# A change to a kernel

A Trainium2 kernel in raw Bass. Each change is traced through the code before it is run; then its result is given, and at the end why.

## The inputs

The reference program's inputs, by name, type and shape:

~~~text
L0_attn_a_x: float32 [4, 512, 128]
L0_attn_a_W: float32 [400, 128]
L0_attn_b_Wi: float32 [128, 128]
L0_attn_b_Wf: float32 [128, 128]
L0_attn_b_Wg: float32 [128, 128]
L0_attn_b_conv_i: float32 [128, 4]
L0_attn_b_conv_f: float32 [128, 4]
L0_attn_b_g_norm_weight: float32 [128]
L0_attn_b_Wo: float32 [128, 128]
L0_ffn_gate_w: float32 [8, 128]
L0_ffn_expert_bias: float32 [8]
L0_ffn_w1: float32 [8, 128, 352]
L0_ffn_w2: float32 [8, 352, 128]
L0_ffn_w3: float32 [8, 128, 352]
~~~

## The kernel

This version passes the check below. Parts that the changes do not touch are left out, as marked.

~~~python
from contextlib import ExitStack
import concourse.bass as bass
from concourse import mybir
F32 = mybir.dt.float32
BF16 = mybir.dt.bfloat16
I32 = mybir.dt.int32
U32 = mybir.dt.uint32
ALU = mybir.AluOpType
ACT = mybir.ActivationFunctionType
AX = mybir.AxisListType
ADD, SUB, MUL = ALU.add, ALU.subtract, ALU.mult
P = 128
B, T, C = 4, 512, 128
NT = B * T // P
# ... lines 15 to 17 left out
GH = 4
NG = H // GH
GROUPS = B * NG
NE, HID = 8, 352
HC = [(0, 128), (128, 128), (256, 96)]
HP = P * len(HC)
TOPK = 2
HT = NT // 2
JOBS = 23
# ... lines 27 to 43 left out
def block_at(r, i, j):
    if i == j:
        return PLAN.index(("diag", r)), P * j
    if j == 1:
        return PLAN.index(("mid", r - r % 2)), 256 * (r % 2) + P * (i - 2)
    u = PLAN.index(("far", r))
    return (u, P * (i - 1)) if j == 0 else (u, 384)
def build(nc, x, W, Wi, Wf, Wg, conv_i, conv_f, gnw, Wo, gate_w, ebias, w1, w2, w3, out):
    x_rows = x.rearrange("b (t p) c -> p (b t) c", p=P)
    out_rows = out.rearrange("b (t p) c -> p (b t) c", p=P)
    xs_d = [nc.dram_tensor(f"scaled_rows{m}", [HT * TOPK * P, C], F32, kind="Internal").ap() for m in range(4)]
    parts_d = nc.dram_tensor("parts", [2, 2, H, 5, HS, T], BF16, kind="Internal").ap()
    gates_d = nc.dram_tensor("gates", [B, 2, 3, H, T], BF16, kind="Internal").ap()
    yr_d = [nc.dram_tensor(f"token_out{m}", [(HT * TOPK + JOBS) * P, C], F32, kind="Internal").ap() for m in range(4)]
    with ExitStack() as ctx:
# ... lines 59 to 62 left out
        ps = ctx.enter_context(nc.psum_tensor("ps", [P, 8, 512], F32))
# ... lines 64 to 67 left out
        trib = sb("trib", [P, P], BF16)
        onesb = sb("onesb", [P, P], BF16)
        negmask = sb("negmask", [P, TB, P], BF16)
        iom8 = sb("iom8", [P, NE])
        iojob = sb("iojob", [P, JOBS])
        io128 = sb("io128", [P, HT])
        carry1 = sb("carry1", [P, NE, HT])
# ... lines 75 to 80 left out
        ebt = sb("ebt", [P, NE])
        WT = sb("WT", [P, 3 * C + H])
        gwT = sb("gwT", [P, NE])
        xt = sb("xt", [P, NT, C])
        xh = sb("xh", [P, NT, C])
        xT = sb("xT", [P, NT * P])
        xs = xT[:, :].rearrange("p (i k c) -> p i k c", i=HT, k=TOPK)
# ... lines 88 to 94 left out
        s_x = [sem(f"s_x{b}") for b in range(B)]
# ... lines 96 to 109 left out
        def link(ins, who="dve"):
            count[who] += 1
            engine, done = own[who]
            ins.then_inc(done, 1)
            engine.wait_ge(done, count[who])
# ... lines 115 to 117 left out
        def norm_number(n, b):
            return b if n == 0 else B + NORMS.index((n, b))
# ... lines 120 to 141 left out
        def norm_moments(n, b):
# ... lines 143 to 148 left out
            v.tensor_scalar(lnv[:, batch(b)], mv[:, batch(b), 1], LN_EPS, None, ADD).then_inc(s_var, 1)
# ... lines 150 to 179 left out
        def turn_scalar(n, b, bank):
# ... lines 181 to 185 left out
            a.activation(xT[:, 512 * b:512 * b + 512], ps[:, bank, :], ACT.Copy).then_inc(s_xT, 1)
        def hf_of(b):
            return b // 2
        L8 = sb("L8", [P, HT, NE])
        V8 = sb("V8", [P, HT, NE])
        Q8 = sb("Q8", [P, HT, NE])
        oh = sb("oh", [P, TOPK, HT, NE])
# ... lines 193 to 195 left out
        chosen = sb("chosen", [P, HT, NE], BF16)
        totE = sb("totE", [P, NE, HT])
        cumE = sb("cumE", [P, NE, HT])
        base = sb("base", [P, HT, NE])
        tiles = sb("tiles", [P, NE])
        ends = sb("ends", [P, NE])
        first = sb("first", [P, NE])
        cmp16 = sb("cmp16", [P, NE, HT])
        cmpj = sb("cmpj", [P, JOBS, NE])
        Q16 = sb("Q16", [P, TOPK, HT, NE])
# ... lines 206 to 211 left out
        injobid = sb("injobid", [P, TOPK * HT, 2, JOBS], BF16)
        idf = sb("idf", [P, JOBS])
        padf = sb("padf", [P, JOBS])
        idh = sb("idh", [P, JOBS])
# ... lines 216 to 219 left out
        room = sb("room", [P, (2 * B + B) * T])
        qk = room[:, 0:2 * B * T].rearrange("p (n b t) -> p n b t", n=2, b=B)
        gk = room[0:3 * H, 2 * B * T:3 * B * T].bitcast(BF16).rearrange("r (b n t) -> r b n t", b=B, n=2)
        w13 = room[:, 0:NE * 2 * HID].rearrange("p (e m h) -> p e m h", e=NE, m=2)
# ... lines 224 to 226 left out
        inlane = rest[:, :, :].rearrange("p n t -> p (n t)").bitcast(BF16).rearrange("p (r l) -> p r l", r=TOPK * HT)
# ... lines 228 to 235 left out
        def key_rows_pool(odd):
            g = nc.gpsimd
            if not odd:
                g.wait_ge(s_std, B)
# ... lines 240 to 244 left out
            g.wait_ge(s_vzp, B)
# ... lines 246 to 252 left out
        w2s = room2[:, 0:NE * len(HC) * C].rearrange("p (e k c) -> p e k c", e=NE, k=len(HC))
# ... lines 254 to 260 left out
        mx = asb("mx", [P, B, 2])
        mxa = asb("mxa", [P, B, 2])
        most = asb("most", [4, 3])
        mostd = asb("mostd", [4, 3, 4])
        fs = asb("fs", [P, B])
        feps = asb("feps", [P, B])
# ... lines 267 to 270 left out
        Gt = asb("Gt", [P, B, TB, H])
        Ct = asb("Ct", [P, B, TB, H])
        dec = asb("dec", [P, B, NOFF, H])
        rowf = asb("rowf", [P, B, TB, H])
# ... lines 275 to 278 left out
        gwr = A[0:NE, 0, 4 * C:5 * C]
# ... lines 280 to 306 left out
        s_part = sem("s_part")
# ... lines 308 to 326 left out
        s_OT = sem("s_OT")
        s_Y = sem("s_Y")
        s_xa = sem("s_xa")
        BK_S, BK_D, BK_OFF, BK_DIA, BK_T = 0, 4, 5, 6, 7
        GATE_UNITS = ((0,), (1, 2, 3))
        BOUND_UNITS = ((0,), (1,), (2, 3))
# ... lines 333 to 342 left out
        PARTS = 8
        STORES = 16 * 8
        def proj_sync():
            sp = nc.sync
            for b in range(B):
# ... lines 348 to 353 left out
        def fill_sync():
# ... lines 355 to 362 left out
            sp.dma_start(gates, bc(onesb[0:6, :].unsqueeze(1), [6, gates.shape[1], P])).then_inc(s_fill, 16)
# ... lines 364 to 384 left out
        def store_piece_sync(b, which, k):
            nc.sync.dma_start(parts_d[b % 2, which, :, k, :, :], part[:, b % 2, which, k % 3, :]).then_inc(s_store, 16)
        def store_sync(b, which):
            for k in range((3, 5)[which]):
                store_piece_sync(b, which, k)
        def rows_of_sync(b, slot, which, first, n, done):
            sp = nc.sync
            src = parts_d[b % 2, which, first:first + n]
            at = first % 8
            for k in range(3):
                to = (QS, KS)[which][24 * k:24 * k + 24, slot, at:at + n, :]
                pieces = src[:, 0:3] if which == 0 else src[:, k:k + 3]
                sp.dma_start(to, pieces.rearrange("h k d t -> (k d) h t")).then_inc(done, 16)
        def first_stack_sync():
            sp = nc.sync
            sp.wait_ge(s_part, 1)
            store_piece_sync(0, 1, 0)
            store_piece_sync(0, 1, 3)
            sp.wait_ge(s_part, 3)
            store_piece_sync(0, 1, 1)
            store_piece_sync(0, 1, 4)
            sp.wait_ge(s_part, 4)
            store_piece_sync(0, 1, 2)
            sp.wait_ge(s_part, 5)
# ... lines 409 to 412 left out
            sp.wait_ge(s_part, 7)
            store_piece_sync(0, 0, 1)
            sp.wait_ge(s_part, PARTS)
# ... lines 416 to 425 left out
        def stack_sync(n):
            sp, b, half, slot = nc.sync, n // 2, n % 2, n % 2
            if half == 0:
                sp.wait_ge(s_part, PARTS * (b + 1))
# ... lines 430 to 448 left out
        def const_pool():
# ... lines 450 to 460 left out
            g.memset(onesb[:, :], 1.0).then_inc(s_const, 1)
# ... lines 462 to 469 left out
            for b in range(1, B):
                norm_root(0, b)
            key_rows_pool(False)
            part1(trib, 1.0)
            triangle(trib, ALU.is_ge, 0.0, -1, [[1, P]], -1)
            g.iota(iom8[:, :], [[1, NE]], base=-8, channel_multiplier=0, allow_small_or_imprecise_dtypes=True).then_inc(s_const, 1)
# ... lines 476 to 499 left out
        def weights_tensor():
# ... lines 501 to 506 left out
            pe.transpose(ps[:, 7, 3 * P + H:3 * P + H + NE], gwr[:, :], ident[0:NE, 0:NE]).then_inc(s_wT, 1)
# ... lines 508 to 511 left out
        def queries_keys_tensor(b):
# ... lines 513 to 516 left out
            for at, n in enumerate((1, 0)):
                if b:
                    pe.wait_ge(s_qk, 2 * b - 1 + at)
                pe.matmul(ps[:, 2 + n, :], WT[:, C * n:C * n + C], xT[:, T * b:T * b + T],
                          start=True, stop=True).then_inc(s_qkp, 1)
        def values_tensor(b):
# ... lines 523 to 525 left out
            for t in range(TB):
                i = TB * b + t
                ins = pe.matmul(ps[:, 4 + t // 2, 256 * (t % 2):256 * (t % 2) + C + H], xT[:, P * i:P * i + P],
# ... lines 529 to 556 left out
        def proj_scalar(b):
            a = nc.scalar
            if b == 0:
                a.wait_ge(s_wT, 1)
                a.activation(WT[:, :], ps[:, 7, 0:3 * C + H], ACT.Copy).then_inc(s_wTc, 1)
                a.activation(gwT[:, :], ps[:, 7, 3 * C + H:3 * C + H + NE], ACT.Copy).then_inc(s_wTc, 1)
# ... lines 563 to 595 left out
        def gate_totals_vector(u):
# ... lines 597 to 603 left out
            for i in range(2, TB):
                link(v.tensor_tensor(Ct[:, bs, i, :], Ct[:, bs, i - 1, :], whole[:, :, i - 1], ADD))
            v.tensor_tensor(Gt[:, bs, 1:TB, :], Ct[:, bs, 1:TB, :], own[:, :, 1:TB], ADD).then_inc(s_gt, 1)
# ... lines 607 to 643 left out
        def bound_scale_vector(u):
            v = nc.vector
            first, last = BOUND_UNITS[u][0], BOUND_UNITS[u][-1] + 1
            n = 2 * (last - first)
            v.wait_ge(s_mxa, u + 1)
            own, both = fs[:, first:last], mxa[:, first:last, :]
# ... lines 650 to 654 left out
            v.tensor_scalar(feps[:, first:last], own, LOG_EPS, None, MUL).then_inc(s_fs, 1)
        def first_parts_vector(b, n, steps=range(4)):
            v = nc.vector
            pt = part[:, b]
            done = PARTS * b + (0 if n else 4)
            scale = fs[:, b:b + 1]
            for step in steps:
                if step:
                    v.wait_ge(s_part, done + step)
                if step == 0 and n == 1:
                    ins = v.tensor_copy(pt[:, 1, 0, :], qk[:, 1, b, :])
                elif step == 0:
                    ins = v.tensor_scalar(pt[:, 0, 0, :], qk[:, 0, b, :], scale, None, MUL)
                elif step == 1 and n == 1:
                    ins = v.tensor_tensor(rest[:, 1, :], qk[:, 1, b, :], pt[:, 1, 0, :], SUB)
                elif step == 1:
                    ins = v.scalar_tensor_tensor(rest[:, 0, :], qk[:, 0, b, :], scale, pt[:, 0, 0, :], MUL, SUB)
                elif step == 2:
                    ins = v.tensor_copy(pt[:, n, 1, :], rest[:, n, :])
                else:
                    ins = v.tensor_tensor(pt[:, n, 2, :], rest[:, n, :], pt[:, n, 1, :], SUB)
                ins.then_inc(s_part, 1)
        def parts_vector(b, step):
            v = nc.vector
            pt = part[:, b % 2]
# ... lines 680 to 686 stand in the diff
                    ins = v.tensor_tensor(rest[:, 1, :], qk[:, 1, b, :], pt[:, 1, 0, :], SUB)
                ins.then_inc(s_part, 1)
            else:
                v.wait_ge(s_part, done + 6)
                v.tensor_tensor(pt[:, n, 2, :], rest[:, n, :], pt[:, n, 1, :], SUB).then_inc(s_part, 1)
        def parts_scalar(b, step):
            a = nc.scalar
            n, k = (step - 1) % 2, step // 5
            if step == 1:
                a.wait_ge(s_store, STORES * (b - 1))
                a.wait_ge(s_fs, bound_unit(b) + 1)
                a.wait_ge(s_qk, 2 * b + 2)
            if k:
                a.wait_ge(s_part, PARTS * b + 4)
                a.activation(part[:, b % 2, n, 1, :], rest[:, n, :], ACT.Copy).then_inc(s_part, 1)
            elif n == 0:
                a.activation(part[:, b % 2, 0, 0, :], qk[:, 0, b, :], ACT.Copy, scale=fs[:, b:b + 1]).then_inc(s_part, 1)
            else:
                a.activation(part[:, b % 2, 1, 0, :], qk[:, 1, b, :], ACT.Copy).then_inc(s_part, 1)
        def decayed_pool(b, n):
            g = nc.gpsimd
            if n == 0:
                g.wait_ge(s_exp, 2 * unit_of(b) + 2)
                g.wait_ge(s_vz, b + 1)
                if b >= 2:
                    g.wait_ge(s_pv, 2 * NG * (b - 1))
            j = OFF[n][1]
            g.tensor_tensor(vp[:, b % 2, n, :, :], va[:, TB * b + j, :, :],
                            bc(dec[:, b, n, :].unsqueeze(2), [P, H, VW]), MUL).then_inc(s_vp, 1)
# ... lines 716 to 722 stand in the diff
        def at(U, offset, stage):
            G, n = divmod(U - offset, PAIRS)
            if 0 <= G < GROUPS and n == 0:
# ... lines 726 to 738 stand in the diff
            if U in X_SLOTS:
                bank_t_turns.append(X_SLOTS[U])
        bank_t_turns.append(X_SLOTS[PAIRS * GROUPS])
        def bank_t_released(what):
            pe, kind = nc.tensor, what[0]
            if kind == "head":
                pe.wait_ge(s_E, what[1] + 1)
            elif kind == "turn":
                pe.wait_ge(s_xT, norm_number(*what[1:]) + 1)
            elif kind == "gate":
                pe.wait_ge(s_sg, what[1] + 1)
            elif kind == "means":
                pe.wait_ge(s_ms, what[1] + 1)
            else:
                pe.wait_ge({"logits": s_rd, "ranks": s_rk, "number": s_id}[kind], what[1] + 1)
        def diff_before(hh):
            return max((h for h in range(hh) if diff_banks[h] == diff_banks[hh]), default=-1)
        def scores_tensor(G, p):
# ... lines 757 to 788 left out
            for r in heads_of(p):
                hh = GH * G + r
                if hh == 0:
                    pe.wait_ge(s_vz, B)
                turn = bank_t_turns.index(("head", hh)) if diff_banks[hh] == BK_T else -1
                if turn == 0:
                    pe.wait_ge(s_fs, len(BOUND_UNITS))
                elif turn > 0:
                    bank_t_released(bank_t_turns[turn - 1])
                elif diff_before(hh) >= 0:
                    pe.wait_ge(s_E, diff_before(hh) + 1)
                h = 4 * half + r
                dst = ps[:, diff_banks[hh], :]
# ... lines 802 to 806 left out
        def off_sums_tensor(G):
# ... lines 808 to 815 left out
            for n, (i, j) in enumerate(OFF):
                for r in range(GH):
                    u, col = block_at(r, i, j)
                    ins = pe.matmul(ps[32 * r:32 * r + VW, BK_OFF, P * i:P * i + P], vp[:, b % 2, n, GH * g + r, :],
# ... lines 820 to 831 left out
        def turn_sums_tensor(G):
            pe = nc.tensor
            pe.wait_ge(s_O, G + 1)
            for k in range(7):
                bank, at = (BK_OFF, P * k) if k < 3 else (BK_DIA, P * (k - 3))
                ins = pe.transpose(ps[:, bank, at:at + P], OT[:, k, :], ident[:, :])
            ins.then_inc(s_OT, 1)
        def heads_tensor():
# ... lines 840 to 842 left out
            for U in range(LAST):
# ... lines 844 to 857 left out
                if U in TAIL:
                    job_tensor(TAIL.index(U))
        def heads_vector():
            v = nc.vector
            for U in range(LAST):
# ... lines 863 to 870 left out
                b, k = divmod(U, PAIRS * NG)
                if U == FRONT['totals'] - 1:
                    gate_logs_vector(1)
                if U == FRONT['totals']:
                    gate_totals_vector(1)
                if U == FRONT['parts']:
                    gate_parts_vector(1)
                if U in FRONT['rows']:
                    gate_rows_vector(FRONT['rows'][U])
                if U == FRONT['differences']:
                    gate_differences_vector(1)
                if U in FRONT['bounds']:
                    for n in range(2):
                        bound_vector(FRONT['bounds'][U], n)
                if U == FRONT['most']:
                    bound_most_vector(2)
                if U == FRONT['scale']:
                    bound_scale_vector(2)
                if U in FRONT['clear']:
# ... lines 890 to 899 stand in the diff
        def combine_vector(G):
            v = nc.vector
            b, g = divmod(G, NG)
            v.wait_ge(s_OT, G + 1)
            far, near = (ps[:, bank, :].rearrange("p (k r c) -> p k r c", r=GH, c=32)[:, :, :, 0:VW] for bank in (BK_OFF, BK_DIA))
            hs = slice(GH * g, GH * g + GH)
            v.tensor_tensor(tmp[:], far[:, 0:3], bc(rowf[:, b, 1:TB, hs].unsqueeze(3), [P, 3, GH, VW]), MUL).then_inc(s_Y, 1)
            link(v.tensor_copy(YS[:, 0, hs, :], near[:, 0]))
            v.wait_ge(s_Y, 2 * G + 1)
            v.tensor_tensor(YS[:, 1:TB, hs, :], near[:, 1:4], tmp[:], ADD).then_inc(s_Y, 1)
            v.wait_ge(s_Y, 2 * G + 2)
            if g == NG - 1 and b == B - 1:
                for n in range(3):
                    normal_vector(b, n)
        def normal_vector(b, n):
            v = nc.vector
            if n == 0:
                link(v.reciprocal(rn[:, :, :], YS[:, :, :, HS]))
            if n == 1:
                link(v.tensor_tensor(YS[:, :, :, 0:HS], YS[:, :, :, 0:HS], bc(rn[:, :, :].unsqueeze(3), [P, TB, H, HS]), MUL))
            if n == 2:
                xb = xt[:, TB * b:TB * b + TB, :].rearrange("p t (h d) -> p t h d", h=H)
                v.tensor_tensor(xb, xb, YS[:, :, :, 0:HS], ADD).then_inc(s_xa, 1)
                v.wait_ge(s_xa, b + 1)
# ... lines 924 to 933 left out
        def gate_scalar(G, r):
            a = nc.scalar
            hh = GH * G + r
            a.wait_ge(s_D, hh + 1)
            if hh >= 4:
                a.wait_ge(s_PD, hh - 3)
            a.activation(E[:, hh % 4, :], ps[:, diff_banks[hh], :], ACT.Exp).then_inc(s_E, 1)
        def take_sums_scalar(G):
            a = nc.scalar
            a.wait_ge(s_pv, 2 * G + 2)
            if G:
                a.wait_ge(s_OT, G)
            a.activation(OT[:, :, :].rearrange("p k t -> p (k t)"), ps[:, BK_OFF:BK_DIA + 1, :].rearrange("p k t -> p (k t)")[:, P:1024],
                         ACT.Copy).then_inc(s_O, 1)
        def heads_scalar():
            a = nc.scalar
            for U in range(LAST):
                prepare_heads_scalar(U, True)
                if U < PAIRS * GROUPS:
                    G, p = divmod(U, PAIRS)
                    for r in heads_of(p):
                        gate_scalar(G, r)
                    square_scalar(G, p)
# ... lines 957 to 964 stand in the diff
                    job_scalar(TAIL.index(U))
        def heads_pool():
            g = nc.gpsimd
            for G in range(GROUPS):
                for r in range(GH):
                    u = PLAN.index(("diag", r))
                    hh = GH * G + r
                    g.wait_ge(s_E, hh + 1)
                    g.wait_ge(s_Q, PAIRS * G + u // 2 + 1)
                    w = PP[:, G % 2, u, :]
                    g.tensor_tensor(w, w, E[:, hh % 4, :], MUL).then_inc(s_PD, 1)
                    prepare_heads_pool(hh)
                    n = GH * (G % NG) + r - GH - 2
                    if 0 <= n < NOFF and G // NG + 1 < B:
                        decayed_pool(G // NG + 1, n)
        att.close()
        turned = sb("turned", [P, 2, 4, P])
        silu = sb("silu", [P, 2, HID])
# ... lines 983 to 998 left out
        msq = sb("msq", [P, B, TB])
        rms = sb("rms", [P, B, TB])
        s_ww = sem("s_ww")
        s_lgp = sem("s_lgp")
        s_rd = sem("s_rd")
        s_re = sem("s_re")
        s_M = sem("s_M")
        s_rank = sem("s_rank")
        s_rk = sem("s_rk")
# ... lines 1008 to 1025 left out
        s_back = [sem("s_back0"), sem("s_back1")]
        s_xm = sem("s_xm")
        s_wh = sem("s_wh")
        s_tap = sem("s_tap")
        s_cf = sem("s_cf")
        s_fg = sem("s_fg")
        s_ci = sem("s_ci")
        s_gnh = sem("s_gnh")
        s_raw = sem("s_raw")
        s_th = sem("s_th")
        s_si = sem("s_si")
        s_sg = sem("s_sg")
        s_u = sem("s_u")
        s_rec = sem("s_rec")
        s_og = sem("s_og")
        s_sq = sem("s_sq")
        s_ho = sem("s_ho")
        s_ms = sem("s_ms")
        s_rt = sem("s_rt")
# ... lines 1045 to 1057 stand in the diff
        def later(first, scale):
            at = {'add x': (0, 1), 'stats x': (1, 2), 'apply x': (2, 3), 'turn x': (3, 4), 'project': (4, 6), 'taps': (4, 6),
                  'conv f': (4, 7), 'tanh': (5, 8), 'conv i': (5, 8), 'gate': (5, 8), 'silu': (6, 9), 'recur': (6, 9),
                  'squares': (7, 10), 'finish': (8, 10), 'means': (8, 10), 'out': (10, 11),
                  'stats y': (10, 12), 'apply y': (11, 13), 'turn y': (12, 14),
                  'logits': 15, 'softmax': 15, 'exp': 15, 'top': 16, 'first': 16, 'second': 17, 'ranks': 18, 'weigh': 17,
                  'scale': scale, 'slots': 18, 'spread': 19, 'lanes': (19, 20), 'number': 20, 'ids': 20, 'experts': 20,
                  'root x': (-2, -1), 'rms': (6, 8), 'root y': (8, 10)}
            return {k: tuple(n + first for n in slots) if type(slots) is tuple else slots + first for k, slots in at.items()}
# ... lines 1067 to 1078 stand in the diff
                bank_t_released(X_USES[X_USES.index(which) - 1])
        def turn_x_tensor(n, b):
            bank_x_tensor("turn", n, b)
            turn_tensor(n, b, BK_X)
        def weights_sync():
            sp = nc.sync
            sp.wait_ge(s_part, PARTS * B)
            sp.wait_ge(s_store, STORES * B)
            sp.dma_start(w13[:, :, 0, 0:HID], w1.rearrange("e c h -> c e h")).then_inc(s_ww, 16)
            sp.dma_start(w13[:, :, 1, 0:HID], w3.rearrange("e c h -> c e h")).then_inc(s_ww, 16)
            for k, (h0, hw) in enumerate(HC):
                sp.dma_start(w2s[0:hw, :, k, :], w2[:, h0:h0 + hw, :].rearrange("e p c -> p e c")).then_inc(s_ww, 16)
        def prepare_tensor(m, stage):
            pe = nc.tensor
            n, hf = 1 + 2 * (m // 2), m % 2
            if stage == "logits":
                pe.wait_ge(s_xT, norm_number(n, 2 * hf + 1) + 1)
# ... lines 1096 to 1116 stand in the diff
            a = nc.scalar
            if stage == "exp":
                a.wait_ge(s_rd, m + 1)
                a.activation(L8[:], L8[:], ACT.Exp).then_inc(s_re, 1)
            if stage == "high":
                a.wait_ge(s_eq, m + 1)
                a.activation(injobid[:, :, 0, :], injob[:], ACT.Copy, scale=idhi[:, 0:1]).then_inc(s_in, 1)
        def scale_scalar(m, part2):
            a = nc.scalar
            hf = m % 2
            a.wait_ge(s_wts, m + 1)
            for i in range(TB * part2, TB * part2 + TB):
                for k in range(TOPK):
                    ins = a.activation(xs[:, i, k, :], xh[:, HT * hf + i, :], ACT.Copy, scale=wts[:, k, i:i + 1])
            ins.then_inc(s_scaled, 1)
        def prepare_vector(m, stage):
            v = nc.vector
            hf = m % 2
            def e8(ap):
                return bc(ap.unsqueeze(2), [P, HT, NE])
            def both(ap):
                return bc(ap.unsqueeze(1), [P, TOPK, HT, NE])
            def iom():
                return bc(iom8[:, :].unsqueeze(1), [P, HT, NE])
            if stage == "softmax":
                v.wait_ge(s_lgp, m + 1)
# ... lines 1143 to 1149 stand in the diff
                v.wait_ge(s_re, m + 1)
                link(v.tensor_reduce(m1[:, :], L8[:], AX.X, ADD))
                link(v.reciprocal(m1[:, :], m1[:, :]))
                link(v.tensor_tensor(L8[:], L8[:], e8(m1[:, :]), MUL))
                link(v.tensor_tensor(V8[:], L8[:], bc(ebt[:, :].unsqueeze(1), [P, HT, NE]), ADD))
            for k in range(TOPK):
                if stage != ("first", "second")[k]:
                    continue
                link(v.tensor_reduce(m1[:, :], V8[:], AX.X, ALU.max))
                link(v.tensor_tensor(Q8[:], V8[:], e8(m1[:, :]), ALU.is_equal))
                link(v.tensor_tensor(Q8[:], Q8[:], iom(), MUL))
                link(v.tensor_reduce(m2[:, :], Q8[:], AX.X, ALU.min))
                link(v.tensor_tensor(oh[:, k], iom(), e8(m2[:, :]), ALU.is_equal))
                if k == 0:
                    link(v.scalar_tensor_tensor(V8[:], oh[:, 0], NEG, V8[:], MUL, ADD))
                else:
                    v.tensor_tensor(chosen[:], oh[:, 0], oh[:, 1], ADD).then_inc(s_M, 1)
            if stage == "weigh":
                link(v.tensor_tensor(Q16[:], oh[:], both(L8[:]), MUL))
                v.tensor_reduce(wts[:], Q16[:], AX.X, ADD).then_inc(s_wts, 1)
# ... lines 1170 to 1177 stand in the diff
                link(v.tensor_tensor(cmp16[:], bc(cumE[:, :, HT - 1:HT], [P, NE, HT]), bc(io128[:, :].unsqueeze(1), [P, NE, HT]), ALU.is_gt))
                link(v.tensor_reduce(tiles[:, :], cmp16[:], AX.X, ADD))
                link(v.tensor_tensor_scan(ends[:, :], ones[:, 0:NE], tiles[:, :], 0.0, MUL, ADD))
                link(v.tensor_tensor(first[:, :], ends[:, :], tiles[:, :], SUB))
                link(v.tensor_tensor(cumE[:], cumE[:], totE[:], SUB))
                link(v.scalar_tensor_tensor(cumE[:], bc(first[:, :].unsqueeze(2), [P, NE, HT]), float(P), cumE[:], MUL, ADD))
                v.tensor_tensor(base[:], rank, cumE[:].rearrange("p e t -> p t e"), ADD).then_inc(s_rk, 1)
                v.wait_ge(s_rk, m + 1)
            if stage == "spread":
                link(v.tensor_tensor(Q16[:], oh[:], both(base[:]), MUL))
                link(v.tensor_reduce(slotf[:], Q16[:], AX.X, ADD))
                link(v.tensor_copy(sloti[:], slotf[:]))
                link(v.tensor_scalar(jobi[:], sloti[:], 7, None, ALU.logical_shift_right))
                link(v.tensor_copy(jobof[:], jobi[:]))
                link(v.scalar_tensor_tensor(lane[:], jobof[:], -float(P), slotf[:], MUL, ADD))
            if stage == "spread2":
                flat = jobof[:].rearrange("p k t -> p (k t)")
                wide = [P, TOPK * HT, JOBS]
                v.tensor_tensor(injob[:], bc(iojob[:, :].unsqueeze(1), wide), bc(flat.unsqueeze(2), wide), ALU.is_equal).then_inc(s_eq, 1)
                v.wait_ge(s_eq, m + 1)
                v.tensor_tensor(injobid[:, :, 1, :], injob[:], bc(idlo[:].rearrange("p k t -> p (k t)").unsqueeze(2), wide), MUL).then_inc(s_in, 1)
            for k in range(TOPK):
                if stage != f"lanes{k}":
                    continue
                half = [P, HT, P]
                v.tensor_tensor(inlane[:, HT * k:HT * k + HT, :], bc(iolane[:, :].unsqueeze(1), half),
# ... lines 1204 to 1211 stand in the diff
                v.tensor_scalar(id_in[:, hf, :], idf[:, :], float(TOPK * HT * P - 1), None, ALU.min).then_inc(s_id, 1)
            if stage == "experts":
                link(v.tensor_tensor(cmpj[:], bc(iojob[:, :].unsqueeze(2), [P, JOBS, NE]), bc(ends[:, :].unsqueeze(1), [P, JOBS, NE]), ALU.is_ge))
                link(v.tensor_reduce(jobf[:, :], cmpj[:], AX.X, ADD))
                link(v.tensor_scalar(jobf[:, :], jobf[:, :], float(NE - 1), None, ALU.min))
                v.tensor_copy(job_expert[:, hf, :], jobf[:, :]).then_inc(s_job, 1)
        VECTOR_STAGES = ("softmax", "top", "first", "second", "weigh", "slots", "spread", "spread2", "lanes0", "lanes1", "ids", "experts")
        def prepare_heads_tensor(U):
            for b in range(3):
                if U == IN_HEADS[f"turn{b}"]:
                    turn_x_tensor(1, b)
            for stage in ("logits", "ranks", "number"):
                if U == IN_HEADS[stage]:
                    prepare_tensor(0, stage)
        def prepare_heads_scalar(U, exp):
            if exp and U == IN_HEADS["exp"]:
                prepare_scalar(0, "exp")
            if exp and U == IN_HEADS["high"] + 1:
                prepare_scalar(0, "high")
            for b in range(3):
                if not exp and U in IN_HEADS[f"apply{b}"]:
                    norm_scalar(b, IN_HEADS[f"apply{b}"].index(U))
            for k in range(2):
# ... lines 1235 to 1241 stand in the diff
                if U == IN_HEADS[f"sums{b}"]:
                    norm_sums(1, b)
                if U == IN_HEADS[f"moments{b}"]:
                    norm_moments(1, b)
            for stage in VECTOR_STAGES:
                if U == IN_HEADS[stage]:
                    prepare_vector(0, stage)
        def prepare_heads_pool(hh):
            if hh in ROOTS_IN_HEADS:
                norm_root(1, ROOTS_IN_HEADS[hh])
            if hh >= FIRST_FETCH:
                gather_pool(hh - FIRST_FETCH)
        def scaled_sync(m):
            sp = nc.sync
            flat = xs_d[m].rearrange("(p i k) c -> p i k c", p=P, i=HT)
            for k in range(2):
                sp.wait_ge(s_scaled, 2 * m + k + 1)
                sp.dma_start(flat[:, TB * k:TB * k + TB], xs[:, TB * k:TB * k + TB]).then_inc(s_xs, 16)
        def gather_pool(J):
# ... lines 1261 to 1265 left out
            if J == 0:
                g.wait_ge(s_store, STORES * B)
# ... lines 1268 to 1287 left out
        def add_vector(layer, b):
# ... lines 1289 to 1291 left out
            link(v.tensor_tensor(y[:, :, 0, :], y[:, :, 0, :], y[:, :, 1, :], ADD))
            v.tensor_tensor(xt[:, batch(b), :], xt[:, batch(b), :], y[:, :, 0, :], ADD).then_inc(s_xm, 1)
# ... lines 1294 to 1323 left out
        experts = {}
        def load_expert(J):
            m, s = divmod(J, JOBS)
            experts[J] = nc.tensor.value_load(job_expert[0:1, m % 2, s:s + 1], min_val=0, max_val=NE - 1)
        def up_tensor(J):
# ... lines 1329 to 1333 left out
            e = experts[J]
# ... lines 1335 to 1343 left out
        def down_tensor(J):
# ... lines 1345 to 1347 left out
            e = experts[J]
# ... lines 1349 to 1378 left out
        def between_tensor(m, s):
            if m == 0:
                if s == IN_FIRST["turn"]:
                    turn_x_tensor(1, 3)
                at = IN_FIRST
            elif m < 3:
                at = IN_LATER[m]
                for k in range(2):
                    b = 2 * m - 2 + k
                    if s == at["turn x"][k]:
                        turn_x_tensor(2, b)
                for k in range(2):
# ... lines 1391 to 1395 left out
                    if s == at["turn y"][k]:
# ... lines 1397 to 1399 left out
            for stage in ("logits", "ranks", "number"):
# ... lines 1401 to 1431 left out
        def between_scalar(m, s):
            if m == 0:
                at = IN_FIRST
                if s == at["turn"]:
                    turn_scalar(1, 3, BK_X)
            elif m < 3:
                at = IN_LATER[m]
                for k in range(2):
# ... lines 1440 to 1444 left out
                    if s == at["turn x"][k]:
                        turn_scalar(2, b, BK_X)
                for k in range(2):
# ... lines 1448 to 1452 left out
                    if s == at["turn y"][k]:
                        turn_scalar(3, b, BK_X)
            else:
                return
            if s == at["exp"]:
                prepare_scalar(m + 1, "exp")
            if s == at["spread"]:
                prepare_scalar(m + 1, "high")
# ... lines 1461 to 1482 left out
        def between_vector(m, s):
# ... lines 1484 to 1526 left out
            for stage in VECTOR_STAGES:
                place = at["spread"] if stage == "spread2" else at["lanes"][int(stage[-1])] if stage[:-1] == "lanes" else at[stage]
# ... lines 1529 to 1544 left out
        def project_tensor(b):
# ... lines 1546 to 1549 left out
            for k, bank in enumerate((BK_F, BK_I)):
# ... lines 1551 to 1554 left out
                pe.matmul(ps[:, bank, :], win[:, k, :], xT[:, T * b:T * b + T], start=True, stop=True).then_inc(s_raw, 1)
            bank_x_tensor("gate", b)
            pe.matmul(ps[:, BK_X, :], win[:, 2, :], xT[:, T * b:T * b + T], start=True, stop=True).then_inc(s_raw, 1)
        def taps_scalar(b):
# ... lines 1559 to 1568 left out
            a.activation(sg[:, b % 2, :], ps[:, BK_X, :], ACT.Silu).then_inc(s_sg, 1)
        def conv_vector(b, k):
            v = nc.vector
            bank, to, done = ((BK_F, fg, s_cf), (BK_I, ui, s_ci))[k]
            v.wait_ge(s_tap, 2 * b + k + 1)
            for d in range(1, CONV_K):
                tap = cw[:, k, CONV_K - 1 - d:CONV_K - d]
                ins = v.scalar_tensor_tensor(to[:, b % 2, d:T], ps[:, bank, 0:T - d], tap, to[:, b % 2, d:T], MUL, ADD)
                if d < CONV_K - 1:
                    link(ins)
            ins.then_inc(done, 1)
# ... lines 1580 to 1587 left out
        def gate_vector(b):
            v = nc.vector
            v.wait_ge(s_th, b + 1)
            v.tensor_scalar(fg[:, b % 2, :], th[:, b % 2, :], 0.5, 0.5, MUL, ADD).then_inc(s_fg, 1)
        def recur_vector(b):
# ... lines 1593 to 1599 left out
            v.tensor_tensor_scan(rec[:, b % 2, :], fg[:, b % 2, :], ui[:, b % 2, :], 0.0, MUL, ADD).then_inc(s_rec, 1)
# ... lines 1601 to 1615 left out
        def finish_tensor(b):
# ... lines 1617 to 1624 left out
            for t in range(TB):
                ins = pe.matmul(ps[:, BK_X, t:t + 1], osq[:, b % 2, P * t:P * t + P], ones[:, 0:1], start=True, stop=True)
            ins.then_inc(s_ho, 1)
        def means_vector(b):
            v = nc.vector
            v.wait_ge(s_ho, b + 1)
            v.tensor_scalar(msq[:, b, :], ps[:, BK_X, 0:TB], 1.0 / C, LN_EPS, MUL, ADD).then_inc(s_ms, 1)
# ... lines 1632 to 1635 left out
        def output_vector(b):
            v = nc.vector
            v.wait_ge(s_rt, b + 1)
            for t in range(TB):
                i = TB * b + t
                v.scalar_tensor_tensor(xt[:, i, :], ps[:, out_bank(b), P * t:P * t + P], rms[:, b, t:t + 1], xt[:, i, :], MUL, ADD).then_inc(s_xr, 1)
# ... lines 1642 to 1671 left out
        def _(sp):
# ... lines 1673 to 1675 left out
            for n in range(1, 2 * B):
                if n == 2 * B - 1:
# ... lines 1678 to 1688 left out
            for b in range(B):
                back_sync(1, b)
                if b % 2:
                    for b2 in (b - 1, b):
                        sp.wait_ge(s_xm, B + b2 + 1)
                        sp.dma_start(out_rows[:, batch(b2), :], xt[:, batch(b2), :]).then_inc(s_out, 16)
            sp.wait_ge(s_out, 16 * B)
# ... lines 1696 to 1781 left out
def kernel(**inputs):
# ... lines 1783 to 1792 left out
    args.append(nc.dram_tensor("out_0_dram", (B, T, C), F32, kind="ExternalOutput").ap())
# ... lines 1794 to 1796 left out
~~~

## The check

Each version is built for the chip and then run in the instruction-level simulator with its race detector on. The run must end, and the outputs must be finite and agree with the reference within bounds. A version can fail by a data race, a semaphore race, a deadlock, NaN or inf, wrong values, a read of memory that it has not written, or a refusal by the build. The simulator fills memory that was never written with NaN and refuses most reads of bytes that still belong to an earlier tile.

## Change 1, to the kernel above

~~~diff
--- before.py
+++ after.py
@@ -680,7 +680,7 @@
             done = PARTS * b
             n = (step - 1) % 2
             if step in (3, 4):
-                v.wait_ge(s_part, done + 2)
+                v.wait_ge(s_part, done + (1, 3)[step - 3])
                 if n == 0:
                     ins = v.scalar_tensor_tensor(rest[:, 0, :], qk[:, 0, b, :], fs[:, b:b + 1], pt[:, 0, 0, :], MUL, SUB)
                 else:
@@ -716,7 +716,9 @@
         AT_OFF, AT_DIA = PAIRS + 3, PAIRS + 4
         AT_TAKE, AT_TURN = PAIRS + 3, 2 * PAIRS + 1
         LAST = PAIRS * (GROUPS + 1) + 4
-        AT_NORMAL = (8, 9, 10)
+        AT_NORMAL = {7: (0, 1), 8: (2,)}
+        PARTS_SCALAR = {1: 1, 2: 2, 8: 5, 9: 6}
+        PARTS_VECTOR = {4: 3, 5: 4, 12: 7, 13: 8}
         FRONT = {'totals': 1, 'parts': 2, 'rows': {3: 1, 4: 2, 5: 3}, 'differences': 6, 'clear': {1: 5, 3: 6},
                  'bounds': {5: 2, 6: 3}, 'most': 7, 'scale': 8}
         T_STARTS = 10
@@ -726,13 +728,12 @@
                 stage(G)
         def heads_of(p):
             return [PLAN[u][1] for u in (2 * p, 2 * p + 1) if PLAN[u][0] == "diag"]
-        X_SLOTS = {37: ("turn", 1, 0), 57: ("turn", 1, 1), 58: ("logits", 0), 64: ("ranks", 0), 69: ("number", 0), 80: ("turn", 1, 2)}
-        X_HELD = (37, 38, 57, 58, 59, 60, 64, 65, 66, 69, 70, 71)
+        X_SLOTS = {44: ("turn", 1, 0), 54: ("turn", 1, 1), 80: ("turn", 1, 2)}
         diff_banks, bank_t_turns = [], []
         for U in range(PAIRS * GROUPS):
             for r in heads_of(U % PAIRS):
                 hh = len(diff_banks)
-                other = U >= T_STARTS and U not in X_HELD and (hh == 0 or diff_banks[-1] == BK_D)
+                other = U >= T_STARTS and diff_banks[-1] == BK_D
                 diff_banks.append(BK_T if other else BK_D)
                 if other:
                     bank_t_turns.append(("head", hh))
@@ -890,10 +891,11 @@
                     if U == 1:
                         v.wait_ge(s_vz, B)
                     v.memset(ps[:, FRONT['clear'][U], :], 0.0).then_inc(s_zb, 1)
-                if 0 < b < B - 1 and k in (3, 4, 7, 8):
-                    parts_vector(b + 1, k)
+                if 0 < b < B - 1 and k in PARTS_VECTOR:
+                    parts_vector(b + 1, PARTS_VECTOR[k])
                 if b and k in AT_NORMAL:
-                    normal_vector(b - 1, AT_NORMAL.index(k))
+                    for n in AT_NORMAL[k]:
+                        normal_vector(b - 1, n)
                 prepare_heads_vector(U)
                 if U in TAIL:
                     job_vector(TAIL.index(U))
@@ -957,8 +959,8 @@
                 b, k = divmod(U, PAIRS * NG)
                 if U == FRONT['differences'] + 1:
                     decays_scalar(1)
-                if 0 < b < B - 1 and k in (1, 2, 5, 6):
-                    parts_scalar(b + 1, k)
+                if 0 < b < B - 1 and k in PARTS_SCALAR:
+                    parts_scalar(b + 1, PARTS_SCALAR[k])
                 at(U, AT_TAKE, take_sums_scalar)
                 prepare_heads_scalar(U, False)
                 if U in TAIL:
@@ -1045,13 +1047,13 @@
         s_xr = sem("s_xr")
         BK_A, BK_B, BK_R, BK_Y, BK_F, BK_I, BK_X = 0, 1, 3, 4, 5, 6, 7
         TAIL = [81, 83, 85, 87]
-        IN_HEADS = {'sums0': 31, 'moments0': 32, 'apply0': (34, 35), 'turn0': 37, 'sums1': 51, 'moments1': 52, 'apply1': (54, 55),
-                    'turn1': 57, 'logits': 58,
-                    'softmax': 59, 'exp': 60, 'top': 61, 'first': 62, 'second': 63, 'ranks': 64, 'weigh': 64, 'scale0': 65,
-                    'scale1': 66, 'slots': 65, 'spread': 66, 'spread2': 67, 'high': 67, 'lanes0': 67, 'lanes1': 68, 'number': 69,
-                    'ids': 70, 'experts': 71, 'sums2': 71, 'moments2': 73, 'apply2': (77, 78), 'turn2': 80}
+        IN_HEADS = {'sums0': 31, 'moments0': 32, 'apply0': (34, 39), 'turn0': 44, 'sums1': 48, 'moments1': 49, 'apply1': (50, 51),
+                    'turn1': 54, 'logits': 56, 'softmax': 57, 'exp': 58, 'top': 59, 'first': 60, 'second': 61, 'ranks': 63, 'weigh': 61,
+                    'scale0': 62,
+                    'scale1': 63, 'slots': 63, 'spread': 64, 'spread2': 65, 'high': 65, 'lanes0': 66, 'lanes1': 67, 'number': 69,
+                    'ids': 71, 'experts': 72, 'sums2': 70, 'moments2': 73, 'apply2': (77, 78), 'turn2': 80}
         FIRST_FETCH = 58
-        ROOTS_IN_HEADS = {26: 0, 42: 1, 59: 2}
+        ROOTS_IN_HEADS = {26: 0, 39: 1, 59: 2}
         IN_FIRST = {'stats': 4, 'apply': 5, 'turn': 6, 'logits': 7, 'softmax': 8, 'exp': 8, 'top': 9, 'first': 10, 'second': 11,
                     'ranks': 12, 'weigh': 12, 'scale': (12, 13), 'slots': 13, 'spread': 14, 'lanes': (15, 16), 'number': 17,
                     'ids': 17, 'experts': 18, 'taps': 19}
@@ -1067,12 +1069,22 @@
         IN_LATER = {1: later(3, (17, 18)), 2: later(1, (18, 19))}
         LAST_SLOT = {0: JOBS, 1: 24, 2: JOBS, 3: JOBS}
         ADDS_IN_LAST = (4, 5)
-        X_USES = [("turn", 1, 0), ("turn", 1, 1), ("logits", 0), ("ranks", 0), ("number", 0), ("turn", 1, 2), ("turn", 1, 3),
+        X_USES = [("turn", 1, 0), ("turn", 1, 1), ("turn", 1, 2), ("turn", 1, 3),
                   ("logits", 1), ("ranks", 1), ("number", 1)]
         for m in (1, 2):
             X_USES += [("turn", 2, 2 * m - 2), ("turn", 2, 2 * m - 1), ("gate", 2 * m - 2), ("gate", 2 * m - 1), ("means", 2 * m - 2), ("means", 2 * m - 1),
                        ("turn", 3, 2 * m - 2), ("turn", 3, 2 * m - 1), ("logits", m + 1), ("ranks", m + 1), ("number", m + 1)]
+        def routing_bank(m):
+            return BK_X if m else BK_OFF
         def bank_x_tensor(*which):
+            if which == ("logits", 0):
+                return
+            if which == ("ranks", 0):
+                nc.tensor.wait_ge(s_rd, 1)
+                return
+            if which == ("number", 0):
+                nc.tensor.wait_ge(s_rk, 1)
+                return
             if which in bank_t_turns:
                 bank_t_released(bank_t_turns[bank_t_turns.index(which) - 1])
             else:
@@ -1096,21 +1108,21 @@
                 bank_x_tensor("logits", m)
                 for i in range(HT):
                     ii = HT * hf + i
-                    ins = pe.matmul(ps[:, BK_X, NE * i:NE * i + NE], xT[:, P * ii:P * ii + P], gwT[:, :], start=True, stop=True)
+                    ins = pe.matmul(ps[:, routing_bank(m), NE * i:NE * i + NE], xT[:, P * ii:P * ii + P], gwT[:, :], start=True, stop=True)
                 ins.then_inc(s_lgp, 1)
             if stage == "ranks":
                 pe.wait_ge(s_M, m + 1)
                 bank_x_tensor("ranks", m)
                 flat = chosen[:].rearrange("p t e -> p (t e)")
-                pe.matmul(ps[:, BK_X, 0:64], trib[:, :], flat, start=True, stop=True)
-                pe.matmul(ps[:, BK_X, 64:128], onesb[:, :], flat, start=True, stop=True).then_inc(s_rank, 1)
+                pe.matmul(ps[:, routing_bank(m), 0:64], trib[:, :], flat, start=True, stop=True)
+                pe.matmul(ps[:, routing_bank(m), 64:128], onesb[:, :], flat, start=True, stop=True).then_inc(s_rank, 1)
             if stage == "number":
                 bank_x_tensor("number", m)
                 pe.wait_ge(s_in, 2 * (m + 1))
                 for r in range(TOPK * HT):
                     if r % HT == 0:
                         pe.wait_ge(s_lane, TOPK * m + r // HT + 1)
-                    ins = pe.matmul(ps[:, BK_X, 0:2 * JOBS], inlane[:, r, :], injobid[:, r, :, :].rearrange("p n j -> p (n j)"),
+                    ins = pe.matmul(ps[:, routing_bank(m), 0:2 * JOBS], inlane[:, r, :], injobid[:, r, :, :].rearrange("p n j -> p (n j)"),
                                     start=(r == 0), stop=(r == TOPK * HT - 1))
                 ins.then_inc(s_idp, 1)
         def prepare_scalar(m, stage):
@@ -1143,7 +1155,7 @@
                 if m == 0:
                     v.wait_ge(s_eb, 16)
                     v.wait_ge(s_const, NCONST)
-                lgt = ps[:, BK_X, 0:64].rearrange("p (t e) -> p t e", e=NE)
+                lgt = ps[:, routing_bank(m), 0:64].rearrange("p (t e) -> p t e", e=NE)
                 link(v.tensor_reduce(m1[:, :], lgt, AX.X, ALU.max))
                 v.tensor_tensor(L8[:], lgt, e8(m1[:, :]), SUB).then_inc(s_rd, 1)
             if stage == "top":
@@ -1170,8 +1182,8 @@
                 v.wait_ge(s_wts, m + 1)
             if stage == "slots":
                 v.wait_ge(s_rank, m + 1)
-                rank = ps[:, BK_X, 0:64].rearrange("p (t e) -> p t e", e=NE)
-                tot = ps[:, BK_X, 64:128].rearrange("p (t e) -> p e t", e=NE)
+                rank = ps[:, routing_bank(m), 0:64].rearrange("p (t e) -> p t e", e=NE)
+                tot = ps[:, routing_bank(m), 64:128].rearrange("p (t e) -> p e t", e=NE)
                 link(v.tensor_copy(totE[:], tot))
                 link(v.tensor_tensor_scan(cumE[:].rearrange("p e t -> p (e t)"), carry1[:].rearrange("p e t -> p (e t)"),
                                           totE[:].rearrange("p e t -> p (e t)"), 0.0, MUL, ADD))
@@ -1204,8 +1216,8 @@
                                 bc(lane[:, k, :].unsqueeze(2), half), ALU.is_equal).then_inc(s_lane, 1)
             if stage == "ids":
                 v.wait_ge(s_idp, m + 1)
-                link(v.tensor_copy(idh[:, :], ps[:, BK_X, 0:JOBS]))
-                link(v.tensor_tensor(idf[:, :], ps[:, BK_X, JOBS:2 * JOBS], idh[:, :], ADD))
+                link(v.tensor_copy(idh[:, :], ps[:, routing_bank(m), 0:JOBS]))
+                link(v.tensor_tensor(idf[:, :], ps[:, routing_bank(m), JOBS:2 * JOBS], idh[:, :], ADD))
                 link(v.scalar_tensor_tensor(padf[:, :], idf[:, :], 0.0, idpad[:, :], ALU.is_equal, MUL))
                 link(v.scalar_tensor_tensor(idf[:, :], idf[:, :], -float(TOPK * HT), padf[:, :], ADD, ADD))
                 link(v.tensor_copy(id_out[:, hf, :], idf[:, :]))
@@ -1235,7 +1247,7 @@
                 if exp and U == IN_HEADS[f"scale{k}"]:
                     scale_scalar(0, k)
             for b in range(3):
-                if not exp and U + 1 == IN_HEADS[f"turn{b}"]:
+                if not exp and U + (2 if b < 2 else 1) == IN_HEADS[f"turn{b}"]:
                     turn_scalar(1, b, BK_X)
         def prepare_heads_vector(U):
             for b in range(3):
~~~

### Trace

1. The hunks, in order.
   - `parts_vector`: the `s_part` wait becomes `done + (1, 3)[step - 3]`.
   - Slot tables: `AT_NORMAL`, `PARTS_SCALAR`, `PARTS_VECTOR`.
   - `X_SLOTS` shrinks to 44, 54, 80. `X_HELD` goes, and `other` loses `hh == 0`.
   - `heads_vector` and `heads_scalar` use the new tables.
   - `IN_HEADS` and `ROOTS_IN_HEADS` get new slots.
   - `X_USES` loses logits, ranks and number of half 0.
   - `routing_bank(m)` sends those three of half 0 to `BK_OFF` (bank 5), with new waits in `bank_x_tensor`: none, `s_rd` 1, `s_rk` 1.
   - The matmuls of `prepare_tensor` and the reads of `prepare_vector` use that bank.
   - `turn_scalar` for b < 2 is issued two slots ahead.

2. Sizes. `to = ...[24 * k:24 * k + 24` with rows (k d), k of 3 pieces, gives HS = 8, so H = 16, NG = 4, GROUPS = 16. The plan has 4 diag, 2 mid and 4 far units, so PAIRS = 5. This agrees with `X_SLOTS[PAIRS * GROUPS]` = slot 80. Hence `AT_OFF` = 8, `AT_DIA` = 9, `AT_TAKE` = 8, `AT_TURN` = 11.

3. `parts_vector`. For a batch, steps 1 and 2 run on ScalarE and 3 and 4 on VectorE. Step 3 reads `pt[:, 0, 0, :]`, written by step 1. Can count done+1 come from anything else? Step 2 follows step 1 on ScalarE, whose queue is strict FIFO, and step 3 is itself the waiter, so the first increment is step 1's. Step 4 waits done+3, which needs steps 1, 2 and 3 all counted, so `pt[:, 1, 0, :]` is written. Steps 5 and 6 wait done+4. The maps give 1, 2 at k = 1, 2; 3, 4 at k = 4, 5; 5, 6 at k = 8, 9; 7, 8 at k = 12, 13. `step // 5` is 0, 0, 1, 1. For b = 3 the last is U = 53, and `lanes0` reuses `rest` as `inlane` at U = 66 on VectorE, behind `link` waits that cover VectorE's parts work, whose `s_part` wait for done+6 covers ScalarE's reads of `rest`; PE's `s_part` consumers are unaffected. This closes.

4. `other` without `hh == 0`. At hh = 0, U lies below 10, so `U >= T_STARTS` is false and `diff_banks[-1]` is not evaluated. The guard closes it.

5. `normal_vector(1, 0)` and `(1, 1)` fall at U = 47 and `(1, 2)` at U = 48, ahead of `prepare_heads_vector(48)` with `sums1`. `xt` of batch 1 is therefore updated, and waited for by `v.wait_ge(s_xa, b + 1)`, before its moments are taken. This closes.

6. Could the two-slot lead of `turn_scalar` hang? ScalarE in slot 42 now waits for the PE turn of slot 44. PE in slot 44 first passes its scores, and its turn waits on `s_E` and other counts. The order of PLAN and part of `scores_tensor` are left out, so no cycle can be established; the question stays open.

7. Bank 5, who else uses it. `off_sums_tensor(G)` writes columns `P * i`; every off-diagonal pair has i of 1 to 3, so columns 128 to 511. `take_sums_scalar` reads `[:, P:1024]`, so not columns 0 to 127 either. `turn_sums_tensor(G)` does
   `bank, at = (BK_OFF, P * k) if k < 3 else ...`
   so k = 0 writes columns 0 to 127. `combine_vector(G)` reads `far[:, 0:3]`, columns 0 to 383, after `s_OT` reaches G+1.
   The new users: logits write 0:64, ranks 0:128, number 0:46. All of them overlap the k = 0 transpose.

8. Times. With `AT_TURN` = 11, `turn_sums_tensor` stands at U = 5G + 11: 56 (G = 9), 61, 66 (G = 11), 71 (G = 12). Logits are at 56, ranks at 63, number at 69. The VectorE reads are softmax 57, slots 63, ids 71. The dispatch inside PE's slot (lines 844 to 857) is left out, so both orders at U = 56 need a look.

9. U = 56, `turn_sums_tensor(9)` first and logits second. Does logits wait for `combine_vector(9)`? Its waits are `s_xT` for norm (1, 1), raised by ScalarE in slot 52, and `if which == ("logits", 0): return`, which adds none. `combine_vector(9)` reads `far` only after `s_OT` 10 and announces the read by `s_Y`. Logits do not wait on `s_Y`, so they may overwrite columns 0:64 while VectorE has yet to read them.

10. U = 56, logits first. Then `turn_sums_tensor(9)` waits only `pe.wait_ge(s_O, G + 1)`, raised by `take_sums_scalar(9)`, which waits on `s_pv` and `s_OT`. None of these waits on softmax, whose completion is `s_rd`. So the transposes overwrite the logits before the `tensor_reduce` that reads them. Only the transposes-first order fails to order a PE write and a VectorE read of the same columns; the other gives wrong values.

11. Does a middle use depend on that hidden order? Ranks at U = 63 wait `s_M` 1 and `s_rd` 1. `second` is at VectorE slot 61, and the `s_rd` wait covers the logits read. Then `turn_sums_tensor(11)` at U = 66 writes columns 0:128. The slots stage reads `rank` and `tot` and raises `s_rk`. The only new wait on `s_rk` is that of number, at U = 69, three slots after the overwrite. Between 63 and 66 PE has scores, off and diagonal sums. The printed waits among them, `s_E` and `s_O`, lead to ScalarE slots of about 64 and earlier. ScalarE does wait for the routing on VectorE in `high`, but at slot 66 (`IN_HEADS["high"] + 1`), and `s_wts` comes from `weigh` at slot 61, before slots. No printed chain puts the slots read before that write.

12. The last use. Number at U = 69 waits `s_rk`, `s_in` 2 and `s_lane`, so its own write is late enough for slots. The ids stage reads columns 0:46 at VectorE slot 71 and raises `s_id`. `turn_sums_tensor(12)` stands at PE slot 71 and waits only `s_O` 13, while `off_sums_tensor(12)` at U = 68 precedes number and cannot wait for ids. So its transposes overwrite these columns before ids, which stands behind `combine_vector(12)` on VectorE, reads them.

13. Could the hidden heads of `off_sums_tensor` rescue any of this? A wait there on `s_Y` for the previous combine would cover reuse of the turned sums. At U = 58 it comes after logits; at U = 63 it cannot cover slots, which follow `combine_vector(10)` on VectorE. The Trainium skill's PSUM page adds that TensorE against VectorE in one bank and quadrant must be kept apart by semaphore and by bank, not by address. The routing reads also share bank 5 with neighbouring off sums, so even disjoint columns would not be safe.

14. Legality. The matmuls still write fp32 to one PSUM bank and VectorE takes one PSUM operand, so the new bank is legal. `start=True` clears bits in bank 5; logits, ranks and number sit outside the single call of `off_sums_tensor`, whose own flags are left out.

15. Weighing. The parts counters, normals and bank list close. A hang through the earlier turns is only possible. The moved routing bank lacks an order between the logits and the read of `combine_vector(9)` at 56 if the transposes come first, and no printed wait holds `turn_sums_tensor` behind the routing readers at 66 and 71. Wrong numbers could follow, but the unordered PSUM access is met first. The forecast is a data race on bank 5; the remaining doubt is the left-out part of `scores_tensor`.

Verdict before the run: it fails with a data race (chance of passing: 14 in 100).

### Result

The version failed with a data race.

~~~text
PsumBankConflict: PSUM bank conflict (core 0): DVE READ(ps) and the earlier PE WRITE(ps) both use PSUM bank 5, partitions 0-31, and nothing orders them: the earlier instruction is PE instruction #1107 and engine DVE is only synchronized with PE instructions through #1099.
Prior Instruction I-4372 :  PE Matmult out=[dt.float32@ps_set+2616:[[4096, 128], [1, 8]]] in=[dt.float32@gwT_set:[[8, 128], [1, 8]], dt.float32@xT_set+896:[[2048, 128], [1, 128]]] start_tensor_calc=True stop_tensor_calc=True tile_size=(128, 128) tile_position=(0, 0)  update:S[s_lgp]++1
Current Instruction I-10893 : DVE TensorTensor wait:S[s_OT]>=10 out=[dt.float32@tmp_set:[[108, 128], [1, 108]]] in=[dt.float32@ps_set+2560:[[4096, 128], [32, 12], [1, 9]], dt.float32@rowf_set+148:[[256, 128], [16, 3], [1, 4], [0, 9]]] op=AluOpType.mult  update:S[s_Y]++1
~~~

## Trying a fix

Step 9 found it: PE #1107 is the last logits matmul, offset 2616 = 2560 + 56, and the DVE read waiting `s_OT` 10 is `combine_vector(9)`, synchronized only through #1099. Steps 11 to 13 cover ranks and number; each use needs a gap between combine and off sums.

~~~diff
--- before.py
+++ after.py
@@ -807,4 +807,6 @@
                           skip_group_check=True).then_inc(s_D, 1)
         def off_sums_tensor(G):
+            if G in (10, 11, 13):
+                nc.tensor.wait_ge({10: s_rd, 11: s_rk, 13: s_id}[G], 1)
             pe = nc.tensor
             b, g = divmod(G, NG)
@@ -1049,8 +1051,8 @@
         TAIL = [81, 83, 85, 87]
         IN_HEADS = {'sums0': 31, 'moments0': 32, 'apply0': (34, 39), 'turn0': 44, 'sums1': 48, 'moments1': 49, 'apply1': (50, 51),
-                    'turn1': 54, 'logits': 56, 'softmax': 57, 'exp': 58, 'top': 59, 'first': 60, 'second': 61, 'ranks': 63, 'weigh': 61,
+                    'turn1': 54, 'logits': 57, 'softmax': 57, 'exp': 58, 'top': 59, 'first': 60, 'second': 61, 'ranks': 62, 'weigh': 61,
                     'scale0': 62,
-                    'scale1': 63, 'slots': 63, 'spread': 64, 'spread2': 65, 'high': 65, 'lanes0': 66, 'lanes1': 67, 'number': 69,
-                    'ids': 71, 'experts': 72, 'sums2': 70, 'moments2': 73, 'apply2': (77, 78), 'turn2': 80}
+                    'scale1': 63, 'slots': 62, 'spread': 64, 'spread2': 65, 'high': 65, 'lanes0': 66, 'lanes1': 67, 'number': 72,
+                    'ids': 72, 'experts': 72, 'sums2': 70, 'moments2': 73, 'apply2': (77, 78), 'turn2': 80}
         FIRST_FETCH = 58
         ROOTS_IN_HEADS = {26: 0, 39: 1, 59: 2}
@@ -1078,11 +1080,6 @@
             return BK_X if m else BK_OFF
         def bank_x_tensor(*which):
-            if which == ("logits", 0):
-                return
-            if which == ("ranks", 0):
-                nc.tensor.wait_ge(s_rd, 1)
-                return
-            if which == ("number", 0):
-                nc.tensor.wait_ge(s_rk, 1)
+            if which[-1] == 0 and which[0] in ("logits", "ranks", "number"):
+                nc.tensor.wait_ge(s_Y, 2 * {"logits": 9, "ranks": 10, "number": 12}[which[0]] + 1)
                 return
             if which in bank_t_turns:
~~~

Logits, ranks and number now stand at 57, 62 and 72, after the far reads of groups 9, 10 and 12; the off sums at 58, 63 and 73 wait for the routing reads. Each window is closed on both sides. The new TensorE waits could hang if a left-out dispatch order puts a combine or routing read behind later TensorE work, and an earlier-hidden fault may show. A pass is more likely than not. Chance of passing: 73 in 100.

The patched version failed with a data race.

~~~text
RaceCondition: Single-core race (core 0)
READ(xt) without proper synchronization with prior op WRITE(xt) which is DVE instruction #373, but this READ is only synchronized with DVE instructions through #371.
Prior Instruction I-11158 : DVE TensorTensor out=[dt.float32@xt_set+1536:[[2048, 128], [1, 512]]] in=[dt.float32@xt_set+1536:[[2048, 128], [1, 512]], dt.float32@YS_set:[[576, 128], [9, 64], [1, 8]]] op=AluOpType.add  update:S[s_xa]++1
Current Instruction I-11165 : DVE BNStats wait:S[s_xa]>=4 out=[dt.float32@st6_set+72:[[96, 128], [1, 6]]] in=[dt.float32@xt_set+1536:[[2048, 128], [1, 128]]] 
~~~

### A second try, on top of the first

The bank 5 message is gone; the new one shows a fault the first hid. `xt_set+1536` is batch 3, written by DVE #373; the BNStats waits `s_xa` 4 and is synchronized only through #371. `LAST` = 5 * 17 + 4 = 89, so U reaches 88. U = 87 and 88 give b = 4 with k = 7 and 8: the new `AT_NORMAL` runs all three steps of `normal_vector(3, n)`. `combine_vector(15)` already runs them, through `b == B - 1`. Its addition raised `s_xa` to 4; the one at U = 88 raises it to 5, which no wait counts, and adds batch 3 twice. The old slots 8, 9, 10 reached only the reciprocal at U = 88. The repair must confine the slot table to batches 0 to 2; the parts tables already have such a guard.

~~~diff
--- before.py
+++ after.py
@@ -896,5 +896,5 @@
                 if 0 < b < B - 1 and k in PARTS_VECTOR:
                     parts_vector(b + 1, PARTS_VECTOR[k])
-                if b and k in AT_NORMAL:
+                if 0 < b < B and k in AT_NORMAL:
                     for n in AT_NORMAL[k]:
                         normal_vector(b - 1, n)
~~~

With b held below 4, batch 3 is normalized once, inside `combine_vector(15)`, so the fourth `s_xa` increment belongs to its only addition and the wait for 4 covers it. Batches 0 to 2 keep their slots at U = 27, 28, 47, 48, 67 and 68. Apart from `s_dve`, which `link` counts itself, no semaphore target depends on the removed calls among printed lines. The risk left is a later fault in the jobs, which the failed run may not have reached. Chance of passing: 87 in 100.

The patched version passed the check.

The run passed: with `0 < b < B` the second pass over batch 3 is gone, and the bank waits hold without a hang in the simulator; the patched version was not run on a chip. The patch cures both faults and keeps half 0's routing in bank 5. PE now waits for `combine_vector` and for the routing reads, and number moves from slot 69 to 72. The ranks and number waits were not tested alone. That every combine comes before its window rested on left-out dispatch lines. The group and slot numbers are written out by hand, so a new plan must recount them.

## Why change 1 failed

The deciding rule is the message's: the accesses of two engines to one bank on the same partition quadrant need an order, even for disjoint columns. The Trainium skill's PSUM page agrees, guarding by bank and quadrant. Before the change half 0's routing used bank 7, where `bank_t_released` ties each user to its predecessor's read, and `X_HELD` kept differences out while a result was pending.

The hazard is real on the chip too: accesses that overlap in time raise `PSUM_COLLISION`, and sums overwritten before the read would be wrong.

The second fault's rule: a wait for at least a count does not cover a later write whose increment comes beyond that count, and this in-place addition must run once per batch. Before the change only the slot numbers kept the loop's extra trips from the addition.

The trace in hindsight. The forecast was right. Step 9 decided it: transposes first, then logits that never wait for `combine_vector(9)`. The first result settles the order left open in step 8, and step 10's other order did not occur.

Step 5, "This closes", is false: it tried only U = 47 and 48. Slots 87 and 88 run `normal_vector(3, 0)`, `(3, 1)` and `(3, 2)` again. Step 15, "normals ... close", fails with it. The second run showed this fault. Step 3's "PE's `s_part` consumers" has no support in the printed lines: outside the parts code, the printed waits on `s_part` stand on the sync engine.

The pairs of steps 11 and 12 were never reported by a run; the patched version orders both. The hang that step 6 left open did not occur in the patched version, which keeps the two-slot lead. Steps 11 and 13 rest partly on left-out lines.

To carry over. When results move to another PSUM bank, check that each new write is ordered after the last reader of that bank's earlier contents, and that the bank's next writer is ordered after the new reader. When a slot table is changed, run it to the final trips past the last batch.
